# A change to a kernel

A Trainium2 kernel in Tile for eight cores. Each change is traced through the code before it is run; then its result is given, and at the end why.

## The inputs

From the reference program:

~~~python
kernel_name = 'mk_seq_postln_d1_jaxref_r8_33ce8c'
_drawn_inputs = setup_float32
def setup_float32(seed: int=0):
    np.random.seed(seed)
    _w = jnp.asarray
    def _L0_attn_setup():
        import math
        import jax, jax.numpy as jnp
        import numpy as np
        B, C, D = (4, 256, 128)
        DQ = DV = 64
        H = 16
        key = jax.random.key(0)
        kx, kq, kk, kv, kw = jax.random.split(key, 5)
        x = jax.random.normal(kx, (B, C, D), dtype=jnp.float32)
        Q = jax.random.normal(kq, (DQ, D, H), dtype=jnp.float32) / math.sqrt(D)
        K = jax.random.normal(kk, (DQ, D, H), dtype=jnp.float32) / math.sqrt(D)
        V = jax.random.normal(kv, (DV, D, H), dtype=jnp.float32) / math.sqrt(D)
        W = jax.random.normal(kw, (D, DV, H), dtype=jnp.float32) / math.sqrt(DV)
        return {'x': x, 'Q': Q, 'K': K, 'V': V, 'W': W}
    _L0_attn_in = _L0_attn_setup()
    def _L0_ffn_setup():
        import jax, jax.numpy as jnp
        import numpy as np
        TOP_K = 2
        key = jax.random.key(0)
        k1, k2, k3, k4 = jax.random.split(key, 4)
        B, T, D, F, E = (2, 128, 128, 256, 8)
        x = jax.random.normal(k1, (B, T, D), dtype=jnp.float32)
        Wg = jax.random.normal(k2, (D, E), dtype=jnp.float32) * 0.02
        W1 = jax.random.normal(k3, (E, D, F), dtype=jnp.float32) * 0.02
        W2 = jax.random.normal(k4, (E, F, D), dtype=jnp.float32) * 0.02
        return {'x': x, 'Wg': Wg, 'W1': W1, 'W2': W2}
    _L0_ffn_in = _L0_ffn_setup()
    _d = {'L0_attn_x': _L0_attn_in['x'], 'L0_attn_Q': _L0_attn_in['Q'], 'L0_attn_K': _L0_attn_in['K'], 'L0_attn_V': _L0_attn_in['V'], 'L0_attn_W': _L0_attn_in['W'], 'L0_ffn_Wg': _L0_ffn_in['Wg'], 'L0_ffn_W1': _L0_ffn_in['W1'], 'L0_ffn_W2': _L0_ffn_in['W2']}
    _x0 = _d['L0_attn_x']
    _d['L0_attn_x'] = jax.random.normal(jax.random.fold_in(jax.random.key(0), 1), (4, 512, 128), dtype=_x0.dtype)
    del _x0
    return _d
def setup_float32(seed=0):
    import zlib
    import numpy as np
    out = dict(_drawn_inputs(seed))
    spreads = {}
    factors = {'L0_attn_Q': 8.0, 'L0_attn_K': 8.0}
    for name, (base, spread) in spreads.items():
        noise = np.random.default_rng([zlib.crc32(name.encode()), seed]).standard_normal(out[name].shape)
        drawn = base * np.exp(spread * noise) if base else spread * noise
        out[name] = jnp.asarray(drawn.astype(out[name].dtype))
    for name, factor in factors.items():
        out[name] = (out[name] * factor).astype(out[name].dtype)
    return out
def setup_inputs():
    return {k: jnp.asarray(v).astype(jnp.bfloat16) for k, v in setup_float32(0).items()}
~~~

## The kernel

This version passes the check below.

~~~python
from contextlib import ExitStack
from concourse import bass, mybir
from concourse.libnrt import PhysicalAddress, get_dma_mask_from_physical, logical_to_physical_core_id
from concourse.masks import make_identity
BF = mybir.dt.bfloat16
F32 = mybir.dt.float32
I32 = mybir.dt.int32
ACT = mybir.ActivationFunctionType
ALU = mybir.AluOpType
ET = mybir.EngineType
AX = mybir.AxisListType
HD = [p + 4 * j for p in range(4) for j in range(2)]
BASE = (0, 384, 768, 512)
CHIP = [list(range(8))]
def input_shard_spec():
    heads = (None, None, "hbm")
    return {
        "L0_attn_x": (("core_a", "core_b"), None, None),
        "L0_attn_Q": heads,
        "L0_attn_K": heads,
        "L0_attn_V": heads,
    }
def kernel(tc, ins, outs):
    nc = tc.nc
    out = outs[0]
    x, Q, K, V, W = (ins["L0_attn_" + n] for n in "xQKVW")
    Wg, W1, W2 = ins["L0_ffn_Wg"], ins["L0_ffn_W1"], ins["L0_ffn_W2"]
    with (
        tc.sbuf_pool(name="const", bufs=1) as cp,
        tc.sbuf_pool(name="work", bufs=3) as wp,
        tc.psum_pool(name="ps", bufs=5) as pp,
        tc.psum_pool(name="py", bufs=2) as py,
        tc.psum_pool(name="pz", bufs=1) as pz,
        tc.manual_schedule(engines={ET.PE, ET.Activation, ET.DVE, ET.SP, ET.Pool}),
        ExitStack() as stack,
    ):
        Qs = cp.tile([64, 128, 8], BF, name="Qs")
        Ks = cp.tile([64, 128, 8], BF, name="Ks")
        nc.gpsimd.dma_start(out=Ks[:], in_=K[:])
        ident = cp.tile([128, 128], BF, name="ident")
        make_identity(nc, ident[:])
        mask = cp.tile([128, 128], BF, name="mask")
        nc.gpsimd.memset(mask[:], 1.0)
        for odd in range(2):
            half = mask[64 * odd : 64 * odd + 64, :].rearrange("p (a b) -> p a b", a=2)
            nc.gpsimd.affine_select(out=half, in_=half, compare_op=ALU.is_ge, fill=0.0, base=-odd, pattern=[[odd, 2], [1, 64]], channel_multiplier=-1)
        Vs = cp.tile([64, 128, 8], BF, name="Vs")
        Ws = cp.tile([128, 64, 16], BF, name="Ws")
        xs = cp.tile([128, 2, 256], BF, name="xs")
        nc.sync.dma_start(out=xs[:], in_=x[0].rearrange("(kb p two) d -> p kb (two d)", p=128, two=2))
        nc.scalar.dma_start(out=Qs[:], in_=Q[:])
        h_act = nc.scalar.partition_id() % 2
        nc.scalar.preload_act_table_set("natural_log_exp_and_others")
        nc.sync.dma_start(out=Vs[:], in_=V[:])
        nc.sync.dma_start(out=Ws[:], in_=W[:])
        W1s = cp.tile([128, 8, 256], BF, name="W1s")
        W2s = cp.tile([128, 8, 2, 128], BF, name="W2s")
        Wgs = cp.tile([128, 8], BF, name="Wgs")
        nc.gpsimd.dma_start(out=Wgs[:], in_=Wg[:])
        nc.sync.dma_start(out=W1s[:], in_=W1[:].rearrange("e d f -> d e f"))
        nc.sync.dma_start(out=W2s[:], in_=W2[:].rearrange("e (c f) d -> f e c d", c=2))
        warm = cp.tile([128, 512], BF, name="warm")
        nc.vector.memset(warm[:], 0.0)
        h = nc.vector.partition_id() % 2
        eps = cp.tile([128, 1], F32, name="eps")
        nc.gpsimd.memset(eps[:], 1e-5)
        NP = 4
        P = [cp.tile([128, 1280], BF, name=f"P{n}") for n in range(NP)]
        vsb = cp.tile([128, 4, 8, 65], BF, name="vsb")
        nc.gpsimd.memset(vsb[:, :, :, 64:65], 16.0)
        cent = cp.tile([128, 128], BF, name="cent")
        chalf = cp.tile([128, 128], BF, name="chalf")
        never = cp.tile([128, 128], BF, name="never")
        mean = cp.tile([128, 1], BF, name="mean")
        nc.gpsimd.memset(mean[:], 1.0 / 128.0)
        nc.gpsimd.tensor_scalar(cent[:], ident[:], 1.0 / 128.0, None, op0=ALU.subtract)
        nc.gpsimd.tensor_scalar(chalf[:], cent[:], 0.5, None, op0=ALU.mult)
        every2 = [cp.tile([128, 8, 2, 128], BF, name=f"every{n}") for n in range(2)]
        nc.gpsimd.memset(every2[0][:], 0.0)
        Wr = cp.tile([128, 2, 64, 8], BF, name="Wr")
        nc.gpsimd.tensor_copy(Wr[:], Ws[:].rearrange("p v (c h) -> p c v h", c=2))
        theirs = cp.tile([128, 256], BF, name="theirs")
        other = cp.tile([128, 256], BF, name="other")
        yb = [cp.tile([128, 6, 64, 2], BF, name=f"yb{p}") for p in range(3)]
        yb3 = [cp.tile([128, 2, 64, 2], BF, name=f"yb3{mine}") for mine in range(2)]
        xo = cp.tile([128, 2, 128], BF, name="xo")
        oth = [cp.tile([128, 256], BF, name=f"oth{p}") for p in range(4)]
        bads = cp.tile([128, 8], F32, name="bads")
        def flat(ap):
            return ap.rearrange("p a b -> p (a b)")
        def keep_warm(n, tile):
            for _ in range(n):
                nc.tensor.matmul(tile[:, 0:512], lhsT=warm[:, 0:128], rhs=warm[:], start=True, stop=True, skip_group_check=True)
        wz = pz.tile([128, 512], F32, tag="z", name="wz")
        keep_warm(4, wz)
        M = cp.tile([128, 8, 128], BF, name="M")
        def mprep(lo, hi, copy):
            pm = pp.tile([128, 512], F32, tag="ps", name="pm")
            for hd in range(lo, hi):
                j = hd - lo
                nc.tensor.matmul(pm[:, 128 * j : 128 * j + 128], lhsT=Qs[:, :, HD[hd]], rhs=Ks[:, :, HD[hd]], start=True, stop=True)
            copy(flat(M[:, lo:hi, :]), pm[:, 0 : 128 * (hi - lo)])
        xT = cp.tile([128, 4, 128], BF, name="xT")
        def xtrans():
            pt = pp.tile([128, 1024], BF, tag="ps", name="pt")
            pv5 = pt[:, 0:512].rearrange("p (kb kk two q) -> p kb kk two q", kb=2, kk=2, two=2)
            for kb in range(2):
                for two in range(2):
                    nc.tensor.transpose(pv5[:, kb, :, two, :], xs[:, kb, 128 * two : 128 * two + 128], ident[:])
            nc.vector.tensor_copy(flat(xT[:]), pt[:, 0:512])
        def stay(n):
            keep_warm(n, pp.tile([128, 512], F32, tag="ps", name="idle"))
        qs = {}
        def qproj(s):
            q = wp.tile([128, 512], BF, name="q", bufs=4)
            if s == 0:
                for half, copy in ((0, nc.vector.tensor_copy), (1, nc.scalar.copy)):
                    pq = pp.tile([128, 512], F32, tag="ps", name="pq")
                    nc.tensor.matmul(pq[:, 0:256], lhsT=M[:, s, :], rhs=flat(xT[:, 2 * half : 2 * half + 2, :]), start=True, stop=True)
                    copy(q[:, 256 * half : 256 * half + 256], pq[:, 0:256])
            else:
                pq = pp.tile([128, 512], F32, tag="ps", name="pq")
                nc.tensor.matmul(pq[:], lhsT=M[:, s, :], rhs=flat(xT[:]), start=True, stop=True)
                nc.vector.tensor_copy(q[:], pq[:])
            qs[s] = q
        VT = cp.tile([128, 8, 64], BF, name="VT")
        def vtrans():
            pt = pp.tile([128, 1024], BF, tag="ps", name="pt")
            for j in range(8):
                nc.tensor.transpose(pt[:, 64 * j : 64 * j + 64], Vs[:, :, HD[j]], ident[0:64, 0:64])
            nc.vector.tensor_copy(flat(VT[:]), pt[:, 0:512])
        def vproj(k, copy):
            pv = pp.tile([128, 512], F32, tag="ps", name="pv")
            nc.tensor.matmul(pv[:], lhsT=xT[:, k, :], rhs=flat(VT[:]), start=True, stop=True)
            copy(vsb[:, k, :, 0:64], pv[:].rearrange("p (a b) -> p a b", a=8))
        WT = cp.tile([128, 8, 128], BF, name="WT")
        def wtrans(c, pool, tag):
            pt = pool.tile([128, 512], F32, tag=tag, name="pt")
            for j in range(4):
                nc.tensor.matmul(pt[:, 128 * j : 128 * j + 128], lhsT=Wr[:, c].rearrange("p v h -> p (v h)")[:, j::4], rhs=cent[:], start=True, stop=True)
            return lambda: nc.scalar.copy(flat(WT[:, bass.ds(4 * h_act if c == 0 else 4 - 4 * h_act, 4), :]), pt[:])
        SC = 1.0 / 128.0
        def expo(dst, src):
            nc.scalar.activation(dst, src, ACT.Exp, scale=SC)
        def scores(s, between=lambda: None):
            q, Pb = qs.pop(s), P[s % NP]
            last = s == 7
            def hide(block):
                if last:
                    nc.tensor.matmul(block, lhsT=ident[:], rhs=never[:], start=False, stop=True, skip_group_check=True)
            a = pp.tile([128, 512], F32, tag="ps", name="sa")
            nc.tensor.matmul(a[:], lhsT=xT[:, 0, :], rhs=q[:], start=True, stop=True)
            expo(Pb[:, 0:512], a[:])
            nc.gpsimd.tensor_tensor(Pb[:, 0:128], Pb[:, 0:128], mask[:], op=ALU.mult)
            between()
            b = pp.tile([128, 512], F32, tag="ps", name="sb")
            nc.tensor.matmul(b[:, 0:384], lhsT=xT[:, 1, :], rhs=q[:, 128:512], start=True, stop=not last, skip_group_check=True)
            hide(b[:, 0:128])
            nc.tensor.matmul(b[:, 384:512], lhsT=xT[:, 3, :], rhs=q[:, 384:512], start=True, stop=not last, skip_group_check=True)
            hide(b[:, 384:512])
            expo(Pb[:, 512:1024], b[:])
            if not last:
                d = Pb[:, 512:1280].rearrange("p (a c) -> p a c", a=2)[:, :, 0:128]
                nc.gpsimd.tensor_tensor(d, d, mask[:, None, :].to_broadcast([128, 2, 128]), op=ALU.mult)
            c = pp.tile([128, 512], F32, tag="ps", name="sc")
            nc.tensor.matmul(c[:, 0:256], lhsT=xT[:, 2, :], rhs=q[:, 256:512], start=True, stop=not last, skip_group_check=True)
            hide(c[:, 0:128])
            expo(Pb[:, 1024:1280], c[:, 0:256])
            if s < 6:
                nc.gpsimd.tensor_tensor(Pb[:, 1024:1152], Pb[:, 1024:1152], mask[:], op=ALU.mult)
        def last_masks(s):
            nc.vector.tensor_tensor(P[s % NP][:, 1024:1152], P[s % NP][:, 1024:1152], mask[:], op=ALU.mult)
        rec = cp.tile([128, 8, 4, 1], F32, name="rec")
        yT = cp.tile([128, 8, 256], BF, name="yT")
        def pv(s):
            Pb = P[s % NP]
            y = pp.tile([128, 512], F32, tag="ps", name="y") if s == 7 else py.tile([128, 512], F32, tag="y", name="y")
            yr = y[:, 0:260].rearrange("p (a b) -> p a b", a=4)
            first = True
            for k in (0, 1, 3, 2):
                for t in [*range(k + 1, 4), k]:
                    o = BASE[k] + 128 * t
                    nc.tensor.matmul(yr[:, t, :], lhsT=Pb[:, o : o + 128], rhs=vsb[:, k, s, :], start=first, stop=True, skip_group_check=True)
                    first = False
            yr_of[s] = yr
        yr_of = {}
        def normal(s):
            yr, p, j = yr_of.pop(s), s // 2, s % 2
            nc.vector.reciprocal(rec[:, s], yr[:, :, 64:65])
            nc.vector.tensor_tensor(yb[p][:, bass.ds(2 - 2 * h, 4), :, j], yr[:, :, 0:64], rec[:, s].to_broadcast([128, 4, 64]), op=ALU.mult)
        def invert(s, mine):
            nc.vector.reciprocal(rec[:, s, 2 * mine : 2 * mine + 2], yr_of[s][:, bass.ds(2 * h if mine else 2 - 2 * h, 2), 64:65])
        def normal_half(s, mine):
            nc.vector.tensor_tensor(yb3[mine][:, :, :, s % 2], yr_of[s][:, bass.ds(2 * h if mine else 2 - 2 * h, 2), 0:64], rec[:, s, 2 * mine : 2 * mine + 2].to_broadcast([128, 2, 64]), op=ALU.mult)
        def own(p):
            return flat2(yb[p][:, 2:4] if p < 3 else yb3[1][:])
        def flat2(ap):
            return ap.rearrange("p t v j -> p (t v j)")
        def send_heads(ps):
            for arm in tc.SwitchCoreId([ET.Pool], n=128):
                peer = logical_to_physical_core_id(arm.logical ^ 1, arm.node_id_4)
                pa = PhysicalAddress.from_phys(peer, node_id=arm.node_id_4)
                to = 4 - 4 * (arm.logical % 2)
                for p in ps:
                    cc.remote_dma(oth[p][:], flat2(yb[p][:, to : to + 2] if p < 3 else yb3[0][:]), remote_sem=cc.sems[8 + p // 3], pid=pa.pnc, routing_id=pa.rid, dma_engine_mask=get_dma_mask_from_physical(int(arm) % 128, peer))
            for p in ps:
                if p > 1:
                    cc.wait_inc(cc.sems[6 + p], 16 if p > 2 else 48, acquire=[o[:] for o in oth[0 if p == 2 else p : p + 1]])
        def ytrans(srcs):
            pt = pp.tile([128, 1024], BF, tag="ps", name="pt")
            for i, src in enumerate(srcs):
                for t in range(2):
                    nc.tensor.transpose(pt[:, 256 * i + 128 * t : 256 * i + 128 * t + 128], src[:, 128 * t : 128 * t + 128], ident[:])
            return pt
        def ycopy(copy, slot, n, pt):
            copy(flat(yT[:, slot : slot + n, :]), pt[:, 0 : 256 * n])
        def zacc(slots, start=False):
            for i in slots:
                for t in range(2):
                    nc.tensor.matmul(zT[t], lhsT=WT[:, i, :], rhs=yT[:, i, 128 * t : 128 * t + 128], start=start, stop=True, skip_group_check=True)
                start = False
        ok = cp.tile([128, 32], F32, name="ok")
        bad = cp.tile([128, 1], F32, name="bad")
        flag = cp.tile([1, 1], F32, name="flag")
        flagi = cp.tile([1, 1], I32, name="flagi")
        def in_range():
            recf = rec[:].rearrange("p a b c -> p (a b c)")
            nc.vector.tensor_scalar(ok[:], recf, 1e28, None, op0=ALU.is_lt)
            nc.vector.scalar_tensor_tensor(ok[:], recf, 1e-28, ok[:], op0=ALU.is_gt, op1=ALU.mult, accum_out=bad[:])
        def send_flag():
            nc.vector.tensor_scalar(bad[:], bad[:], 31.5, None, op0=ALU.is_lt)
            cc.remote_dma_broadcast_einops(bads[:], bad[:], remote_sem=cc.sems[4], repeat="R p f -> S p (R f)")
        def gather_flag():
            cc.wait_inc(cc.sems[4], 16, acquire=[bads[:]])
            nc.gpsimd.tensor_reduce(flag[:], bads[:], axis=AX.XYZWC, op=ALU.max)
            nc.gpsimd.tensor_copy(flagi[:], flag[:])
        cc = stack.enter_context(tc.collective(replica_groups=CHIP, shared_outs=[t[:] for t in (bads, other, *oth, *every2)], sems=10))
        xtrans()
        keep_warm(1, wz)
        mprep(0, 2, nc.scalar.copy)
        keep_warm(1, wz)
        qproj(0)
        qproj(1)
        scores(0)
        mprep(2, 6, nc.vector.tensor_copy)
        vtrans()
        scores(1)
        nc.gpsimd.tensor_scalar(never[:], mask[:], 1.0, 1e30, op0=ALU.subtract, op1=ALU.mult)
        qproj(2)
        vproj(0, nc.scalar.copy)
        qproj(3)
        vproj(1, nc.vector.tensor_copy)
        scores(2)
        vproj(2, nc.scalar.copy)
        vproj(3, nc.vector.tensor_copy)
        mprep(6, 8, nc.vector.tensor_copy)
        scores(3)
        wtrans(0, pp, "ps")()
        nc.scalar.copy(xo[:], xT[:, bass.ds(2 * h_act, 2), :])
        qproj(4)
        pv(0)
        normal(0)
        qproj(5)
        pv(1)
        normal(1)
        scores(4)
        pv(2)
        normal(2)
        qproj(6)
        scores(5)
        pv(3)
        normal(3)
        qproj(7)
        ycopy(nc.vector.tensor_copy, 0, 1, ytrans([own(0)]))
        send_heads([0, 1])
        scores(6)
        pv(4)
        normal(4)
        scores(7, lambda: pv(5))
        last_masks(6)
        normal(5)
        pv(6)
        invert(6, 0)
        normal_half(6, 0)
        invert(6, 1)
        ycopy(nc.vector.tensor_copy, 1, 1, ytrans([own(1)]))
        wcopy1 = wtrans(1, pz, "z")
        pv(7)
        wcopy1()
        invert(7, 0)
        normal_half(7, 0)
        send_heads([2, 3])
        invert(7, 1)
        normal_half(6, 1)
        normal_half(7, 1)
        zT = [pool.tile([128, 512], F32, tag=tag, name="zT")[:, 0:128] for pool, tag in ((pz, "z"), (py, "y"))]
        pt2 = ytrans([own(2)])
        pt01 = ytrans([oth[p][:] for p in range(2)])
        pt6 = ytrans([oth[2][:]])
        ycopy(nc.scalar.copy, 2, 1, pt2)
        ycopy(nc.scalar.copy, 6, 1, pt6)
        ycopy(nc.scalar.copy, 4, 2, pt01)
        zacc([1], start=True)
        zacc([0])
        for t in range(2):
            nc.tensor.matmul(zT[t], lhsT=cent[:], rhs=xo[:, t, :], start=False, stop=True, skip_group_check=True)
        zacc([2])
        ycopy(nc.vector.tensor_copy, 3, 1, ytrans([own(3)]))
        zacc([6])
        def by_halves():
            nc.vector.tensor_copy(theirs[:], zT[:, bass.ds(256 - 256 * h, 256)])
            for arm in tc.SwitchCoreId([ET.Pool], n=128):
                peer = logical_to_physical_core_id(arm.logical ^ 1, arm.node_id_4)
                pa = PhysicalAddress.from_phys(peer, node_id=arm.node_id_4)
                cc.remote_dma(other[:], theirs[:], remote_sem=cc.sems[3], pid=pa.pnc, routing_id=pa.rid, dma_engine_mask=get_dma_mask_from_physical(int(arm) % 128, peer))
            cc.wait_inc(cc.sems[3], 16, acquire=[other[:]])
            nc.vector.tensor_tensor(zb[:], zT[:, bass.ds(256 * h, 256)], other[:], op=ALU.add)
        zb = cp.tile([128, 256], BF, name="zb")
        def finish(first):
            n = 0 if first else 1
            every = every2[n]
            s_o = cc.sems[5 * n : 5 * n + 3]
            hs, hT, yos, prods = {}, {}, {}, {}
            def ffn1(e):
                hs[e] = pp.tile([128, 512], F32, tag="ps", name="ph")
                for c in range(2):
                    nc.tensor.matmul(hs[e][:, 256 * c : 256 * c + 256], lhsT=W1s[:, e, 128 * c : 128 * c + 128], rhs=zb[:], start=True, stop=True, skip_group_check=True)
            sq = cp.tile([128, 256], BF, name="sq")
            if first:
                halves = [slice(128 * t, 128 * t + 128) for t in range(2)]
                copies = (nc.vector.tensor_copy, nc.scalar.copy)
                for t in range(2):
                    pt = pp.tile([128, 1024], BF, tag="ps", name="pt")
                    nc.tensor.transpose(pt[:, 0:128], oth[3][:, halves[t]], ident[:])
                    copies[t](yT[:, 7, halves[t]], pt[:, 0:128])
                in_range()
                zacc([4, 5, 3])
                for t in range(2):
                    nc.tensor.matmul(zT[t], lhsT=WT[:, 7, :], rhs=yT[:, 7, halves[t]], start=False, stop=True, skip_group_check=True)
                    copies[t](zb[:, halves[t]], zT[t])
                send_flag()
                nc.vector.tensor_tensor(sq[:, halves[0]], zb[:, halves[0]], zb[:, halves[0]], op=ALU.mult)
                nc.scalar.activation(sq[:, halves[1]], zT[1], ACT.Square)
            else:
                nc.scalar.activation(sq[:], zb[:], ACT.Square)
            zy = [py.tile([128, 512], F32, tag="y", name=f"zy{t}") for t in range(2)]
            z = [zy[t][:, 0:128] for t in range(2)]
            lg = zy[1][:, 256:272].rearrange("p (a b) -> p a b", a=2)
            vz = pz.tile([128, 512], F32, tag="z", name="vz")
            var = vz[:, 0:2].rearrange("p (a b) -> p a b", a=2)
            def bytoken(dst, src, rhs, start, ts=(0, 1)):
                for t in ts:
                    nc.tensor.matmul(dst[t], lhsT=src[:, 128 * t : 128 * t + 128], rhs=rhs, start=start[t], stop=True, skip_group_check=True)
            rs1 = cp.tile([128, 2, 1], F32, name="rs1")
            eps2 = cp.tile([128, 2, 1], F32, name="eps2")
            mx = cp.tile([128, 2, 8], F32, name="mx")
            ex = cp.tile([128, 2, 8], F32, name="ex")
            sm = cp.tile([128, 2, 1], F32, name="sm")
            cmb = cp.tile([128, 2, 8], F32, name="cmb")
            norm = cp.tile([128, 2, 128], BF, name="norm")
            def relu(e, part=slice(0, 512), act=False):
                if e not in hT:
                    hT[e] = wp.tile([128, 2, 256], BF, name="hT", bufs=5)
                if act:
                    nc.scalar.activation(flat(hT[e][:])[:, part], hs[e][:, part], ACT.Relu)
                else:
                    nc.vector.tensor_scalar(flat(hT[e][:])[:, part], hs[e][:, part], 0.0, None, op0=ALU.max)
            def ffn2(e):
                yo = pz.tile([128, 512], F32, tag="z", name="yo") if e % 3 == 1 else pp.tile([128, 512], F32, tag="ps", name="yo")
                for t in range(2):
                    for c in range(2):
                        nc.tensor.matmul(yo[:, 128 * t : 128 * t + 128], lhsT=hT[e][:, c, 128 * t : 128 * t + 128], rhs=W2s[:, e, c, :], start=c == 0, stop=c == 1)
                yos[e] = yo[:, 0:256].rearrange("p (a b) -> p a b", a=2)
            def weigh(e):
                prods[e] = wp.tile([128, 2, 128], BF, name="prod", bufs=8)
                for t in [range(2)] if e < 7 else [range(0, 1), range(1, 2)]:
                    t = slice(t.start, t.stop)
                    nc.vector.tensor_tensor(prods[e][:, t, :], yos[e][:, t, :], cmb[:, t, e : e + 1].to_broadcast([128, t.stop - t.start, 128]), op=ALU.mult)
            def pair(e):
                two = wp.tile([128, 2, 128], BF, name="two")
                nc.gpsimd.tensor_tensor(two[:], prods[e][:], prods[e + 1][:], op=ALU.add)
                prods[e + 1] = two
            def add(e):
                for t in range(2):
                    nc.tensor.matmul(z[t], lhsT=norm[:, t, :], rhs=prods[e][:, t, :], start=False, stop=True, skip_group_check=True)
            bytoken([lg[:, t, :] for t in range(2)], zb, Wgs[:], (True, False))
            ffn1(0)
            bytoken([var[:, t, :] for t in range(2)], sq, mean[:], (True, False))
            for e in range(1, 5):
                ffn1(e)
            bytoken(z, zb, ident[:], (True, False), (0,))
            for t in range(2):
                nc.vector.max(mx[:, t, :], lg[:, t, :])
            nc.vector.tensor_tensor(ex[:], lg, mx[:, :, 0:1].to_broadcast([128, 2, 8]), op=ALU.subtract)
            nc.scalar.activation(rs1[:], var, ACT.Ln, bias=eps[:])
            nc.scalar.activation(eps2[:], var, ACT.Copy, bias=1e-10, scale=1e-5)
            nc.scalar.activation(rs1[:], rs1[:], ACT.Exp, scale=-0.5)
            relu(0, slice(0, 512))
            relu(1, act=True)
            nc.vector.tensor_tensor(ex[:], ex[:], rs1[:].to_broadcast([128, 2, 8]), op=ALU.mult)
            nc.scalar.activation(ex[:], ex[:], ACT.Exp)
            relu(2, slice(0, 256))
            for t in range(2):
                nc.vector.scalar_tensor_tensor(cmb[:, t, :], lg[:, t, :], mx[:, t, 1:2], ex[:, t, :], op0=ALU.is_ge, op1=ALU.mult, accum_out=sm[:, t, :])
            relu(2, slice(256, 512))
            nc.vector.reciprocal(sm[:], sm[:])
            for t in range(2):
                nc.gpsimd.tensor_scalar(norm[:, t, :], ident[:], sm[:, t, :], None, op0=ALU.mult)
            for e in range(8):
                if e >= 3:
                    relu(e, act=True)
                ffn2(e)
                if 0 < e < 4:
                    ffn1(e + 4)
                if e == 5:
                    bytoken(z, zb, ident[:], (True, False), (1,))
                if e == 6:
                    prods[e] = wp.tile([128, 2, 128], BF, name="prod", bufs=8)
                    late = lambda: [nc.scalar.activation(prods[6][:, t, :], yos[6][:, t, :], ACT.Copy, scale=cmb[:, t, 6:7]) for t in range(2)]
                elif e == 7:
                    late()
                    weigh(e)
                else:
                    weigh(e)
                if e in (1, 3):
                    pair(e - 1)
                if first and e == 7:
                    gather_flag()
            for e in (4, 5, 1, 6, 3, 7):
                add(e)
            st2 = cp.tile([128, 2, 6], F32, name="st2")
            mv2 = cp.tile([128, 2, 2], F32, name="mv2")
            rs2 = cp.tile([128, 2, 1], F32, name="rs2")
            o = cp.tile([128, 2, 128], BF, name="o")
            zc = cp.tile([128, 2, 128], BF, name="zc")
            for t in range(2):
                nc.vector.bn_stats(st2[:, t, :], z[t])
            for t in range(2):
                nc.vector.bn_aggr(mv2[:, t, :], st2[:, t, :])
                nc.scalar.activation(rs2[:, t, :], mv2[:, t, 1:2], ACT.Ln, bias=eps2[:, t, :])
            for t in range(2):
                nc.scalar.activation(rs2[:, t, :], rs2[:, t, :], ACT.Exp, scale=-0.5)
            for t in range(2):
                nc.vector.tensor_scalar(zc[:, t, :], z[t], mv2[:, t, 0:1], None, op0=ALU.subtract)
            for t in range(2):
                nc.vector.tensor_scalar(o[:, t, :], zc[:, t, :], rs2[:, t, :], None, op0=ALU.mult)
            for arm in tc.SwitchCoreId([ET.Pool], n=128):
                rank = arm.logical % 8
                cores = [logical_to_physical_core_id(arm.logical - rank + r, arm.node_id_4) for r in range(8)]
                pa = PhysicalAddress.from_phys(cores[0], node_id=arm.node_id_4)
                masks = [get_dma_mask_from_physical(c, cores[0]) for c in cores]
                for t in range(2):
                    for two in range(2):
                        cc.remote_dma(every[64 * t : 64 * t + 64, rank, two, :], o[64 * two : 64 * two + 64, t, :], remote_sem=s_o[2 if rank < 2 else t], pid=pa.pnc, routing_id=pa.rid, dma_engine_mask=masks[rank])
                if rank == 0:
                    engines = [bin(m).count("1") for m in masks]
                    cc.wait_inc(s_o[2], 4 * sum(engines[:2]), acquire=[every[:, 0:2]])
                    for t in range(2):
                        cc.wait_inc(s_o[t], 2 * sum(engines[2:]), acquire=[every[64 * t : 64 * t + 64, 2:8]])
            nc.scalar.dma_start(
                out=out[0].rearrange("(h tq two) d -> tq h (two d)", h=2, two=2),
                in_=every[:, 0:2].rearrange("q r two d -> q r (two d)"))
            for t in range(2):
                eng = nc.gpsimd if t == 0 else nc.sync
                eng.dma_start(
                    out=out[1:4].rearrange("b (h t q two) d -> t q (b h) (two d)", h=2, t=2, two=2)[t],
                    in_=every[64 * t : 64 * t + 64, 2:8].rearrange("q r two d -> q r (two d)"))
        def subtracting():
            big = cp.tile([128, 896], F32, name="big")
            sf = cp.tile([128, 512], F32, name="sf")
            ef = cp.tile([128, 512], BF, name="ef")
            eTf = cp.tile([128, 512], BF, name="eTf")
            qf = cp.tile([128, 128], BF, name="qf")
            col = cp.tile([128, 4], F32, name="col")
            ybf = cp.tile([128, 64, 2], BF, name="ybf")
            nc.gpsimd.memset(every2[1][:], 0.0)
            nc.gpsimd.memset(big[:, 0:384], 0.0)
            nc.gpsimd.memset(big[:, 512:896], -1e30)
            pt = pp.tile([128, 1024], BF, tag="ps", name="pt")
            nc.tensor.transpose(pt[:, 0:128], mask[:], ident[:])
            nc.vector.tensor_scalar(big[:, 384:512], pt[:, 0:128], 1e30, 1e30, op0=ALU.mult, op1=ALU.subtract)
            with tc.For_i(0, 16, 1) as pt_i:
                p, t = pt_i // 4, pt_i % 4
                for j in range(2):
                    pq = pp.tile([128, 512], F32, tag="ps", name="pq")
                    nc.tensor.matmul(pq[:, 0:128], lhsT=M[:, bass.ds(2 * p + j, 1), :].rearrange("p o d -> p (o d)"), rhs=xT[:, bass.ds(t, 1), :].rearrange("p o d -> p (o d)"), start=True, stop=True)
                    nc.vector.tensor_copy(qf[:], pq[:, 0:128])
                    a = pp.tile([128, 512], F32, tag="ps", name="sa")
                    nc.tensor.matmul(a[:], lhsT=qf[:], rhs=flat(xT[:]), start=True, stop=True)
                    nc.vector.tensor_tensor(sf[:], a[:], big[:, bass.ds(384 - 128 * t, 512)], op=ALU.add)
                    nc.vector.reduce_max(col[:, 0:1], sf[:], axis=AX.X)
                    nc.vector.tensor_scalar(col[:, 1:2], col[:, 0:1], -SC, None, op0=ALU.mult)
                    nc.scalar.activation(ef[:], sf[:], ACT.Exp, bias=col[:, 1:2], scale=SC, accum_out=col[:, 2:3])
                    pt = pp.tile([128, 1024], BF, tag="ps", name="pt")
                    for k in range(4):
                        nc.tensor.transpose(pt[:, 128 * k : 128 * k + 128], ef[:, 128 * k : 128 * k + 128], ident[:])
                    nc.vector.tensor_copy(eTf[:], pt[:, 0:512])
                    y = py.tile([128, 512], F32, tag="y", name="y")
                    for k in range(4):
                        nc.tensor.matmul(y[:, 0:64], lhsT=eTf[:, 128 * k : 128 * k + 128], rhs=vsb[:, k, bass.ds(2 * p + j, 1), 0:64].rearrange("p o d -> p (o d)"), start=k == 0, stop=k == 3)
                    nc.vector.reciprocal(col[:, 3:4], col[:, 2:3])
                    nc.vector.tensor_scalar(ybf[:, :, j], y[:, 0:64], col[:, 3:4], 1.0 / 16.0, op0=ALU.mult, op1=ALU.mult)
                pt = pp.tile([128, 1024], BF, tag="ps", name="pt")
                nc.tensor.transpose(pt[:, 0:128], flat(ybf[:]), ident[:])
                nc.vector.tensor_copy(flat(yT[:])[:, bass.ds(512 * p + 128 * t, 128)], pt[:, 0:128])
        finish(True)
        redo = nc.values_load(flagi[0:1, 0:1], min_val=0, max_val=1)
        with tc.If(redo != 0, preferred_fallthrough_block=False):
            subtracting()
            zT = pz.tile([128, 512], F32, tag="z", name="zT")
            for p in range(4):
                nc.tensor.matmul(zT[:], lhsT=WT[:, p, :], rhs=flat(yT[:])[:, 512 * p : 512 * p + 512], start=p == 0, stop=True, skip_group_check=True)
            nc.tensor.matmul(zT[:], lhsT=chalf[:], rhs=flat(xT[:]), start=False, stop=True, skip_group_check=True)
            by_halves()
            finish(False)
~~~

## The check

Each version is built for the chip and then run in the instruction-level simulator with its race detector on. The run must end, and the outputs must be finite and agree with the reference within bounds. A version can fail by a data race, a semaphore race, a deadlock, NaN or inf, wrong values, a read of memory that it has not written, or a refusal by the build. The simulator fills memory that was never written with NaN and refuses most reads of bytes that still belong to an earlier tile. Tile gives a tile its slot at its first write; tiles of one tag take their slots in the order in which the code first writes them, while other ready work may be reordered; a deadlock over slots is found when the kernel is built.

## Change 1, to the kernel above

~~~diff
--- before.py
+++ after.py
@@ -228,7 +228,7 @@
             nc.vector.tensor_scalar(ok[:], recf, 1e28, None, op0=ALU.is_lt)
             nc.vector.scalar_tensor_tensor(ok[:], recf, 1e-28, ok[:], op0=ALU.is_gt, op1=ALU.mult, accum_out=bad[:])
         def send_flag():
-            nc.vector.tensor_scalar(bad[:], bad[:], 31.5, None, op0=ALU.is_lt)
+            nc.vector.tensor_scalar(bad[:], bad[:], 31.5, None, op0=ALU.is_gt)
             cc.remote_dma_broadcast_einops(bads[:], bad[:], remote_sem=cc.sems[4], repeat="R p f -> S p (R f)")
         def gather_flag():
             cc.wait_inc(cc.sems[4], 16, acquire=[bads[:]])
~~~

### Trace

1. The diff has one hunk, in `send_flag`: `is_lt` becomes `is_gt` on `bad`, a [128,1] F32 tile. Shape, engine, `sems[4]` and the broadcast into `bads` stay. Only the value that reaches `flagi` and `redo` changes.

2. What does `bad` hold? `in_range` makes `ok` 1.0 where `rec` is below 1e28 and above 1e-28, and `accum_out=bad[:]` sums 8*4 = 32 entries. All 32 are written: `normal` for s = 0..5, `invert` for s = 6 and 7 with mine 0 and 1. All in range gives 32.0, and one outlier gives 31.0.

3. Are the drawn inputs in range? Q and K entries have deviation 8/sqrt(128) = 0.71. An entry of M sums 64 products of variance 0.25, so its deviation is 4. A score sums 128*128 terms, deviation 512, and `SC` brings that to 4. Extremes near 25 give exp near 1e11, far from 1e28. So `bad` is 32.0 in every row. The old compare gave 0, and the new one gives 1. `tensor_reduce` with max gives 1, `flagi` is 1, inside `max_val=1`, and `redo != 0` is taken on all eight cores. All cores agree, so no peer waits alone.

4. The result now comes from `subtracting()`, `by_halves()` and `finish(False)`. The block was already built, so space and operand rules are unchanged. Its values need tracing.

5. Mask: `big` is 0 in 0:384, the transposed mask as 0 or -1e30 in 384:512, and -1e30 in 512:896. For t = 0 the window is 384:896: block 0 masked, the rest hidden. For t = 2 it is 128:640: blocks 0 and 1 free, block 2 masked, block 3 hidden. For t = 3 it is 0:512, masked in block 3. The transpose turns [key, query] into [query, key], which matches `a` with queries on partitions. The token order inside a block is the same (two, q) for both.

6. Softmax: bias is -max*SC, so exponents are at most 0 and the row sum at least about 1. Hidden entries give exp(-huge) = 0. No inf arises. The factor 1/16 matches the 16.0 column of `vsb` in the direct path.

7. Loop: pt_i = 0 gives p 0, t 0; pt_i = 6 gives p 1, t 2; pt_i = 15 gives p 3, t 3. The last `yT` write is 512*3+384 = 1920 to 2048, the end of 8*256. All 2048 columns are written before the four matmuls read them.

8. Projection: `WT` slots 0..3 hold the core's own heads, since `4 * h_act` places c = 0 for h = 0 and `4 - 4 * h_act` places c = 1 for h = 1. Row order (v, j) equals `ybf`. The residual is `chalf`, half on each of the two cores, so the sum is one `cent` times x. `by_halves` sends the peer's 256 columns and adds the received ones: a full `zb`.

9. Semaphores: `by_halves` uses `sems[3]`, and the second finish uses 5, 6, 7. Earlier use is 0..2, 4, 8 and 9. No count carries over, and each expected total is the same as in the first pass. `gather_flag` is under `first`, so `sems[4]` is waited on once.

10. Is `every2[1]` safe? `nc.gpsimd.memset(every2[1][:], 0.0)` runs in `subtracting` on core 0, while cores 2 to 7 later write remotely into it. The pair exchange orders core 1 behind it through the barriers of the `For_i` loop and `sems[3]`; no printed line orders cores 2 to 7. By time, the memset precedes the 16-trip loop, and every sender must finish its own loop, exchange and FFN, so a physical overwrite is remote. Whether the race detector compares a local write with remote ones across cores is not shown. This stays open as the main risk.

11. `out` is written twice. Both are local DMAs to the same DRAM tensor, whose dependencies Tile tracks, so the second write lands last. The bf16 rounding of `theirs` and of the normalised exponentials is of the size already tolerated; a near-tie in the top-2 gate could shift slightly.

12. Weighing: the inverted flag is certain to select the fallback, which computes the same function. Nothing printed makes it wrong, hang or read unwritten bytes. The riskiest access is the memset in step 10, closed only by the long path in front of the senders; next comes rounding. The forecast is a pass, slower, with a data race as the alternative.

Verdict before the run: it passes the check (chance of passing: 62 in 100).

### Result

The version failed with a data race.

~~~text
concourse.bass_interp.WorkerRaceCondition: Worker process crashed during simulation: 1 (exit code 1)
Worker 1 raised bass_rust.RaceCondition: Multi-core race on every1_159: prior op issued by core 0, current op issued by core 2 (detected on core 0)
WRITE(every1_159) without proper synchronization with prior op WRITE(every1_159) which is core 0 Pool instruction #49, but this WRITE is only synchronized with core 0 Pool instructions through #41.
Prior Instruction I-1828 :  PL Memset out=[dt.bfloat16@every1_159_set:[[2048, 128], [1, 2048]]] mode=Const constant=0  layer=timed_kernel
Current Instruction I-2222 :  PL RemoteDMAHostgenTriggerAnt wait:S[monotonic_255]>=R[Pool_monotonic_255_cnt] out=[dt.bfloat16@every1_159_set+512:[[2048, 64], [1, 128]]] in=[dt.bfloat16@o_2180_set:[[256, 64], [1, 128]]] local_sem_update=SyncUpdate(sync_type='semaphore', id=132, ant_name='DMAHOSTGEN3_88', update_mode='sem-add-imm', update_value=16, update_reg=None) dma_engine_masks=[65535] alu_ops=[0] n_srcs=[1] n_dsts=[1] dst_core_ids=[4] dst_routing_ids=[0] dst_write_sems=[106] dst_write_sem_names=['collective_5_88'] src_core_ids=[256] src_read_sems=[256] src_read_sem_names=['']  layer=timed_k [cut]
Prior Instruction Traceback:
File "kernel.py", line 509, in kernel
subtracting()
File "kernel.py", line 476, in subtracting
nc.gpsimd.memset(every2[1][:], 0.0)
Current Instruction Traceback:
File "kernel.py", line 515, in kernel
finish(False)
File "kernel.py", line 454, in finish
cc.remote_dma(every[64 * t : 64 * t + 64, rank, two, :], o[64 * two : 64 * two + 64, t, :], remote_sem=s_o[2 if rank < 2 else t], pid=pa.pnc, routing_id=pa.rid, dma_engine_mask=masks[rank])
~~~

## Trying a fix

Step 10 found it: core 0's Pool memset #49 of `every2[1]` and core 2's remote write to `every1_159` lack an order; the sender knows Pool only through #41. The clear must precede cross-core synchronization, beside that of `every2[0]`; the inverted compare stays.

~~~diff
--- before.py
+++ after.py
@@ -78,4 +78,5 @@
         every2 = [cp.tile([128, 8, 2, 128], BF, name=f"every{n}") for n in range(2)]
         nc.gpsimd.memset(every2[0][:], 0.0)
+        nc.gpsimd.memset(every2[1][:], 0.0)
         Wr = cp.tile([128, 2, 64, 8], BF, name="Wr")
         nc.gpsimd.tensor_copy(Wr[:], Ws[:].rearrange("p v (c h) -> p c v h", c=2))
@@ -474,5 +475,4 @@
             col = cp.tile([128, 4], F32, name="col")
             ybf = cp.tile([128, 64, 2], BF, name="ybf")
-            nc.gpsimd.memset(every2[1][:], 0.0)
             nc.gpsimd.memset(big[:, 0:384], 0.0)
             nc.gpsimd.memset(big[:, 512:896], -1e30)
~~~

The clear joins that of `every2[0]`, ahead of `tc.collective` and the flag exchange, and the fallback no longer writes the landing buffer locally before the senders. Each tile takes 4096 bytes per partition, so space should hold, and no semaphore count moves. The remaining risk is a fault the race hid: the second use of names such as `o`, or the bf16 rounding of `theirs` shifting a top-2 gate. A pass is expected. Chance of passing: 80 in 100.

The patched version passed the check.

The pass confirms that clearing `every2[1]` beside `every2[0]` removes the race with `is_gt` kept, so the fallback runs and agrees with the reference; neither the second use of `o` nor the rounding of `theirs` hid a failure. It was not run on a chip. The patch cures the fault with the order that `every2[0]` already had. It gives up clearing only in the fallback: every core now clears `every2[1]` on each run.

## Why change 1 failed

A remote write must be ordered behind the owner's earlier write to the same bytes; the message reports that this order is missing. In the branch `by_halves()` exchanges only within pairs, so it carries nothing from core 0 to core 2. Before the change `redo` was 0, and neither access ran.

On a chip core 2's write would come only after sixteen loop trips, an exchange and an FFN, far behind the memset, so only the checker objects.

The trace in hindsight. Step 10 had the place and left it open: "no printed line orders cores 2 to 7". It then leaned on "By time, the memset precedes the 16-trip loop", and step 12 called the access "closed only by the long path in front of the senders". Elapsed time is not synchronization, and the check states that a race detector is on. Calling it unknown whether that detector compares a local write with remote ones does not remove the missing edge.

The printed code decided it. The last printed transfer from core 0 to core 2 before the second `finish` is the broadcast in `send_flag()`, which comes ahead of the memset in the failing version, and `arm.logical ^ 1` keeps `by_halves()` within a pair. In the patched version the memset stands ahead of that broadcast.

Step 4's "The block was already built" covers space and operands only; with `redo` at 0 the passing kernel never executed this memset. Steps 3, 5, 7, 8 and 9 hold on recount.

To carry over. When a change makes an untaken branch run on all cores, list for each buffer that peers write remotely the owner's earlier local reads and writes, and find the semaphore chain from each of them to every sender. A long path in front of the sender is no such chain.
